# A change to a kernel

A Trainium2 kernel in raw Bass. Each change is traced through the code before it is run; then its result is given, and at the end why.

## The inputs

From the reference program:

~~~python
kernel_name = 'mk_conv_preact_d2_conv_nchw512_f8c2ad'
~~~

The reference program's inputs, by name, type and shape:

~~~text
x: float32 [16, 512, 64, 64]
L0_conv_bases: float32 [1, 512, 64]
L1_conv_dw_w: float32 [512, 1, 3, 3]
L1_conv_dw_b: float32 [512]
L1_conv_bn1_g: float32 [512]
L1_conv_bn1_b: float32 [512]
L1_conv_bn1_m: float32 [512]
L1_conv_bn1_v: float32 [512]
L1_conv_pw_w: float32 [512, 512, 1, 1]
L1_conv_pw_b: float32 [512]
L1_conv_bn2_g: float32 [512]
L1_conv_bn2_b: float32 [512]
L1_conv_bn2_m: float32 [512]
L1_conv_bn2_v: float32 [512]
~~~

## The kernel

This version passes the check below. Parts that the changes do not touch are left out, as marked.

~~~python
from contextlib import ExitStack
import concourse.bass as bass
from concourse import mybir
F32 = mybir.dt.float32
F16 = mybir.dt.float16
ALU = mybir.AluOpType
ACT = mybir.ActivationFunctionType
AX = mybir.AxisListType
P = 128
GROUP = 16
STAGES = 3
EPS_NORM = 1e-6
# ... lines 13 to 20 left out
ROWS = 16
MM = 512
def conv_preact_block(
    nc, x, bases, dw_w, dw_b, bn1_g, bn1_b, bn1_m, bn1_v, pw_w, pw_b, bn2_g, bn2_b, bn2_m, bn2_v, out,
):
    B, C, HH, WW = x.shape
    K = bases.shape[2]
    N = HH * WW
    T = C // P
    NT = N // P
    GRP = MM // K
    NG = NT // GRP
# ... lines 33 to 42 stand in the diff
    w_dram = nc.dram_tensor("pw_split", [P, T * 2 * C], F16, kind="Internal").ap()
    with ExitStack() as ctx:
        def sb(name, shape, dt):
            return ctx.enter_context(nc.sbuf_tensor(name, shape, dt))
        step_of = {}
        def sem(name, per, unit=1):
            s = ctx.enter_context(nc.semaphore(name))
            step_of[s] = (per, unit)
            return s
        def nth(s, batch, k):
            per, unit = step_of[s]
            return batch * (per * unit) + k * unit
        feat = sb("feat", [P, T, N], F32)
        feat16 = feat[:].rearrange("p t n -> p (t n)").bitcast(F16).rearrange("p (t s n) -> p t s n", t=T, s=2)
        pix = sb("pix", [P, NT * 2 * C], F16)
        featT = pix[:].rearrange("p (i s c) -> p i s c", s=2, c=C)
        hid = pix[:].rearrange("p (j t s m) -> p j t s m", t=T, s=2, m=MM)
        stage = sb("stage", [P, N], F32)
        pad = sb("pad", [P, (HH + 2) * PW], F32)
        img = pad[:].rearrange("p (h w) -> p h w", w=PW)
        att = sb("att", [P, N], F32)
# ... lines 64 to 69 stand in the diff
        upd = diag[:].rearrange("p a b c -> p (a b c)")[:, 0:C]
        base = diag[:].rearrange("p a b c -> p (a b c)")[:, C:2 * C]
        work = sb("work", [P, 4, MM], F32)
        logit = [work[:, i, :].rearrange("p (i k) -> p i k", k=K) for i in range(2)]
        attn = [work[:, 2 + i, :].rearrange("p (i k) -> p i k", k=K) for i in range(2)]
        h32 = [work[:, 2 * i:2 * i + 2, :] for i in range(2)]
        bT = sb("bT", [P, 2, C], F16)
# ... lines 77 to 82 stand in the diff
        ones16 = sb("ones16", [P, 1], F16)
        small = sb("small", [P, 96], F32)
        col = lambda i, n=1: small[:, i:i + n]
        half_c, mhalf_c = col(0), col(1)
        bn_s = sb("bn_s", [P, NC, 6], F32)
        mv, dev, gm, var_a, s_a, nb_a = col(2, 2), col(4), col(5, 2), col(7), col(8), col(9)
        mx, sm, ri = col(12, GRP), col(20, GRP), col(28, GRP)
        s_col, n2, rt, den = col(36), col(37), col(38), col(39)
        sums, sm1, nmg, sq, var_c, s_c, nb_c = col(40, NC), col(48), col(49), col(50), col(51), col(52), col(53)
# ... lines 92 to 97 left out
        c1 = sb("c1", [P, T], F32)
        i2 = sb("i2", [P, T], F32)
        c2 = sb("c2", [P, T], F32)
        banks = ctx.enter_context(nc.psum_tensor("banks", [P, 8, MM], F32))
        lg_ps = [banks[:, g, :].rearrange("p (i k) -> p i k", k=K) for g in range(4)]
        dw_ps = [banks[:, 2 * i:2 * i + 2, :].rearrange("p a (h w) -> p (a h) w", w=WW) for i in range(2)]
# ... lines 104 to 109 stand in the diff
        prm_in = sem("prm_in", 1, 16)
        w_in = sem("w_in", 1, 16)
# ... lines 112 to 114 left out
        setup_v = sem("setup_v", 1)
        setup_a = sem("setup_a", 1)
        setup_t = sem("setup_t", 1)
        w_saved = sem("w_saved", 1, 16)
        gate = ctx.enter_context(nc.semaphore("gate"))
        x_in = sem("x_in", T, 16)
        a_stat = sem("a_stat", T)
        a_gm = sem("a_gm", T)
        a_dev = sem("a_dev", T)
        a_gv = sem("a_gv", T)
        a_var = sem("a_var", T)
        a_pow = sem("a_pow", T)
        a_nb = sem("a_nb", T)
        a_norm = sem("a_norm", T)
        a_hi = sem("a_hi", T)
        a_lov = sem("a_lov", T)
        a_lop = sem("a_lop", T)
# ... lines 132 to 138 stand in the diff
        att_ok = sem("att_ok", STAGES * NG)
        ahi_ok = sem("ahi_ok", STAGES * NG)
        alo_ok = sem("alo_ok", STAGES * NG)
        max_ok = sem("max_ok", STAGES * NG)
        sm_ok = sem("sm_ok", STAGES * NG)
        ri_ok = sem("ri_ok", STAGES * NG)
        den_ok = sem("den_ok", STAGES * 3)
        up_ok = sem("up_ok", STAGES)
        upc_ok = sem("upc_ok", STAGES)
        fold_ok = sem("fold_ok", STAGES)
        n2_ok = sem("n2_ok", STAGES)
        rt_ok = sem("rt_ok", STAGES)
        base_ok = sem("base_ok", STAGES)
# ... lines 152 to 158 stand in the diff
        c_sum = sem("c_sum", T)
        c_gm = sem("c_gm", T)
        c_nmg = sem("c_nmg", T)
        c_sq = sem("c_sq", T)
# ... lines 163 to 169 left out
        img_ok = sem("img_ok", T * NR)
        dwp_ok = sem("dwp_ok", T * NR)
        tap_ok = sem("tap_ok", T * NR * DVE_TAPS)
        dwm_ok = sem("dwm_ok", T * NR)
        h32_ok = sem("h32_ok", T * NR)
        hhi_ok = sem("hhi_ok", T * NR)
        hlo_ok = sem("hlo_ok", T * NR)
# ... lines 177 to 179 left out
        pw_ok = sem("pw_ok", T * NC)
        r_ok = sem("r_ok", T * NC)
        rmx_ok = sem("rmx_ok", T * NR)
        rmax_ok = sem("rmax_ok", T)
        mask2_ok = sem("mask2_ok", T)
        y_ok = sem("y_ok", T)
        y_out = [sem(f"y_out{i}", T // 2, 16) for i in range(2)]
        SETUP_V = 13 + 4 * T
        block = ctx.enter_context(nc.Block())
# ... lines 189 to 239 stand in the diff
            sp.dma_start(stage[:, 0:T * C].rearrange("p (u c) -> p u c", u=T),
                         pw_w.rearrange("(u p) c h w -> p u (c h w)", p=P)).then_inc(w_in, 16)
            sp.dma_start(work[:, 0, 0:T * K].rearrange("p (t k) -> p t k", t=T),
                         bases.rearrange("o (t p) k -> p t (o k)", p=P)).then_inc(bas_in, 16)
            sp.wait_ge(setup_v, SETUP_V)
            sp.dma_start(w_dram, w16[:].rearrange("p t s c -> p (t s c)")).then_inc(w_saved, 16)
# ... lines 246 to 253 stand in the diff
            for i in range(2):
                sp.wait_ge(y_out[i], nth(y_out[i], B, 0))
        @block.gpsimd
# ... lines 257 to 268 stand in the diff
                        pool.wait_ge(ahi_ok, nth(ahi_ok, b, n + 1))
                        pool.tensor_tensor(a_hl[:, g * GRP:(g + 1) * GRP, 1, :], attn[g % 2],
# ... lines 271 to 276 stand in the diff
                    pool.tensor_tensor(s_c, var_c, mhalf_c, ALU.pow).then_inc(c_pow, 1)
                pow_c(0)
                for t in range(T):
                    for j in range(NR):
                        n = t * NR + j
                        if j == 2 and t + 1 < T:
                            pow_c(t + 1)
                        pool.wait_ge(hhi_ok, nth(hhi_ok, b, n + 1))
# ... lines 285 to 296 stand in the diff
            pool.memset(onesf, 1.0)
# ... lines 298 to 300 left out
            pool.wait_ge(setup_p, 1)
# ... lines 302 to 307 stand in the diff
                               pattern=[[0, 2], [-1, K]], channel_multiplier=1)
            gv = gavg[:].rearrange("p (a k) -> p a k", k=GROUP)
            pool.affine_select(out=gv, in_=gv, compare_op=ALU.is_ge, fill=0.0, base=0,
                               pattern=[[-GROUP, P // GROUP], [0, GROUP]], channel_multiplier=1).then_inc(setup_p, 1)
            pool.wait_ge(setup_p, 2)
            pool.affine_select(out=fv, in_=fv, compare_op=ALU.not_equal, fill=1.0, base=-K,
                               pattern=[[0, 2], [-1, K]], channel_multiplier=1)
            pool.affine_select(out=gv, in_=gv, compare_op=ALU.is_ge, fill=0.0, base=GROUP - 1,
                               pattern=[[GROUP, P // GROUP], [0, GROUP]], channel_multiplier=-1).then_inc(const_ok, 1)
            pool.wait_ge(setup_v, 3)
            pool.tensor_tensor(prm[:, V1, :], prm[:, V1, :], mhalf_c.to_broadcast([P, T]), ALU.pow)
# ... lines 319 to 325 stand in the diff
                body(b, False)
# ... lines 327 to 343 stand in the diff
                    if t == 0:
                        act.wait_ge(brd_ok, nth(brd_ok, b, 1))
                if t > 0:
                    act.wait_ge(dwm_ok, nth(dwm_ok, b, (t - 1) * NR + min(j + 2, NR)))
                act.activation(img[:, 1 + j * ROWS:1 + (j + 1) * ROWS, 1:1 + WW],
                                         feat[:, t, j * CH:(j + 1) * CH].rearrange("p (h w) -> p h w", w=WW),
                                         ACT.Identity, bias=nb_c, scale=s_c).then_inc(img_ok, 1)
            def diagonals(b, t):
                if t > 1:
                    act.wait_ge(dwp_ok, nth(dwp_ok, b, (t - 1) * NR))
                for k in range(PE_TAPS):
                    ins = act.activation(diag[:, t % 2, k, :], ident[:], ACT.Identity, scale=taps[:, t, k:k + 1])
                ins.then_inc(diag_ok, 1)
            def hidden(b, t, j):
# ... lines 358 to 362 left out
                act.activation(hv, dw_ps[n % 2], ACT.Relu, bias=c1[:, t:t + 1]).then_inc(h32_ok, 1)
                act.wait_ge(h32_ok, nth(h32_ok, b, n + 1))
                act.activation(hid[:, 2 * j:2 * j + 2, t, 0, :], h32[n % 2], ACT.Identity).then_inc(hhi_ok, 1)
            def result(b, u, j):
                n = u * NC + j
                act.wait_ge(pw_ok, nth(pw_ok, b, n + 1))
# ... lines 369 to 379 stand in the diff
                            act.activation(logit[g % 2], logit[g % 2], ACT.Exp, scale=1.0 / BASE_SCALE).then_inc(exp_ok, 1)
                        if g >= 1:
                            n = s * NG + g - 1
                            act.wait_ge(att_ok, nth(att_ok, b, n + 1))
                            if g == 1 and s > 0:
# ... lines 385 to 390 stand in the diff
                    act.wait_ge(fold_ok, nth(fold_ok, b, s + 1))
                    act.wait_ge(upc_ok, nth(upc_ok, b, s + 1))
                    act.activation(upd, up_ps, ACT.Square, accum_out=n2).then_inc(n2_ok, 1)
                    if s < STAGES - 1:
                        act.wait_ge(bt_ok, nth(bt_ok, b, s + 1))
                        act.activation(b_hl[:, :, 0, :], up_t, ACT.Identity).then_inc(bhi_ok, 1)
                    else:
                        act.wait_ge(base_ok, nth(base_ok, b, s + 1))
                        act.activation(bT[:, 0, :], base, ACT.Identity).then_inc(bhi_ok, 1)
                squares(b, 0)
                act.wait_ge(blo_ok, nth(blo_ok, b, STAGES))
# ... lines 402 to 417 left out
                        image(b, t + 1, 3)
# ... lines 419 to 437 stand in the diff
            body(B - 1, True)
        @block.vector
        def _(dve):
# ... lines 441 to 447 stand in the diff
                dve.bn_aggr(mv, bn_s[:].rearrange("p j s -> p (j s)")).then_inc(a_stat, 1)
            def spread_a(batch, t):
                dve.wait_ge(a_gm, nth(a_gm, batch, t + 1))
                dve.tensor_copy(gm, st_ps).then_inc(gmc_ok, 1)
                dve.wait_ge(gmc_ok, nth(gmc_ok, batch, t + 1))
                dve.tensor_tensor(dev, mv[:, 0:1], gm[:, 0:1], ALU.subtract).then_inc(dif_ok, 1)
                dve.wait_ge(dif_ok, nth(dif_ok, batch, t + 1))
                dve.tensor_tensor(dev, dev, dev, ALU.mult).then_inc(a_dev, 1)
            def scale_a(batch, t):
                dve.wait_ge(a_gv, nth(a_gv, batch, t + 1))
# ... lines 458 to 467 stand in the diff
                    dve.wait_ge(sub_ok, nth(sub_ok, b, n))
                dve.tensor_reduce(mx, lg_ps[g], AX.X, ALU.max).then_inc(max_ok, 1)
                dve.wait_ge(max_ok, nth(max_ok, b, n + 1))
                dve.tensor_tensor(logit[g % 2], lg_ps[g],
                                            mx.unsqueeze(2).to_broadcast([P, GRP, K]), ALU.subtract).then_inc(sub_ok, 1)
            def normalise(b, n, g):
# ... lines 474 to 476 left out
                dve.tensor_reduce(sm, logit[g % 2], AX.X, ALU.add).then_inc(sm_ok, 1)
# ... lines 478 to 484 left out
            def rebase(b, s):
# ... lines 486 to 493 left out
                dve.tensor_scalar(base, up_ps, den, BASE_SCALE, ALU.mult, ALU.mult).then_inc(base_ok, 1)
                if s < STAGES - 1:
                    dve.wait_ge(bhi_ok, nth(bhi_ok, b, s + 1))
                    dve.tensor_tensor(b_hl[:, :, 1, :], up_t, b_hl[:, :, 0, :], ALU.subtract).then_inc(blo_ok, 1)
                else:
                    dve.wait_ge(bhi_ok, nth(bhi_ok, b, s + 1))
                    dve.tensor_tensor(bT[:, 1, :], base, bT[:, 0, :], ALU.subtract).then_inc(blo_ok, 1)
            def add_x(b, t):
                dve.wait_ge(xr_in, nth(xr_in, b, t + 1))
                for j in range(NC):
                    dve.wait_ge(rec_ok, nth(rec_ok, b, t * NC + j + 1))
                    dve.scalar_tensor_tensor(
                        feat[:, t, j * MM:(j + 1) * MM], mm_ps[j % 2], 1.0 / (BASE_SCALE * ATTN_SCALE),
# ... lines 507 to 512 stand in the diff
                dve.wait_ge(c_gv, nth(c_gv, b, t + 1))
                dve.tensor_scalar(var_c, sd_ps, INV_N, EPS_GN, ALU.mult, ALU.add).then_inc(c_var, 1)
                dve.wait_ge(c_pow, nth(c_pow, b, t + 1))
                dve.tensor_tensor(nb_c, nmg, s_c, ALU.mult).then_inc(c_nb, 1)
            def depthwise(b, t, j):
                n = t * NR + j
                dve.wait_ge(dwp_ok, nth(dwp_ok, b, n + 1))
                for i, k in enumerate(range(PE_TAPS, 9)):
                    dy, dx = k // 3, k % 3
                    dve.scalar_tensor_tensor(
                        dw_ps[n % 2], img[:, j * ROWS + dy:(j + 1) * ROWS + dy, dx:dx + WW],
                        taps[:, t, k:k + 1], dw_ps[n % 2], ALU.mult, ALU.add).then_inc(tap_ok, 1)
                    dve.wait_ge(tap_ok, nth(tap_ok, b, n * DVE_TAPS + i + 1))
                dve.tensor_reduce(hmx[:, j:j + 1], dw_ps[n % 2], AX.XY, ALU.max).then_inc(dwm_ok, 1)
            def prune(b, t):
# ... lines 528 to 530 left out
                dve.tensor_scalar(mask1[:, t:t + 1], hm1, c1[:, t:t + 1], DW_THRESH, ALU.add, ALU.is_ge).then_inc(mask1_ok, 1)
# ... lines 532 to 534 left out
                dve.tensor_scalar(w16[:, t], w16[:, t], mask1[:, t:t + 1], None, ALU.mult).then_inc(w_ok, 1)
            def maxima(b, u, j):
                dve.wait_ge(r_ok, nth(r_ok, b, u * NC + 2 * j + 2))
                dve.tensor_reduce(rmx[:, j:j + 1], res[u % 2][:, j * CH:(j + 1) * CH], AX.X, ALU.max).then_inc(rmx_ok, 1)
            def finish(b, u):
                dve.wait_ge(rmx_ok, nth(rmx_ok, b, (u + 1) * NR))
                dve.tensor_reduce(rm1, rmx, AX.X, ALU.max).then_inc(rmax_ok, 1)
                dve.wait_ge(rmax_ok, nth(rmax_ok, b, u + 1))
                dve.tensor_scalar(mask2, rm1, PW_THRESH, None, ALU.is_ge).then_inc(mask2_ok, 1)
# ... lines 544 to 585 stand in the diff
                ins.then_inc(setup_v, 1)
                dve.wait_ge(setup_v, n[0])
            dve.wait_ge(setup_t, 1)
            step(dve.tensor_copy(prm[:], banks[:, 7, 0:10 * T].rearrange("p (i t) -> p i t", t=T)))
            step(dve.tensor_scalar(prm[:, V1, :], prm[:, V1, :], EPS_BN, None, ALU.add))
            step(dve.tensor_scalar(prm[:, V2, :], prm[:, V2, :], EPS_BN, None, ALU.add))
# ... lines 592 to 605 left out
            for t in range(T):
                step(dve.scalar_tensor_tensor(work[:, 0, t * K:(t + 1) * K], work[:, 0, t * K:(t + 1) * K],
                                              BASE_SCALE, work[:, 1, 0:K], ALU.mult, ALU.mult))
                step(dve.tensor_copy(b0_hl[:, t, 0, :], work[:, 0, t * K:(t + 1) * K]))
                dve.tensor_tensor(b0_hl[:, t, 1, :], work[:, 0, t * K:(t + 1) * K], b0_hl[:, t, 0, :], ALU.subtract)
                dve.wait_ge(setup_a, t + 1)
                step(dve.tensor_tensor(w16[:, t, 1, :], banks[:, t, :], w16[:, t, 0, :], ALU.subtract))
                step(dve.tensor_scalar(taps[:, t, :], taps[:, t, :], prm[:, G1, t:t + 1], None, ALU.mult))
            assert n[0] == SETUP_V, n[0]
# ... lines 615 to 625 stand in the diff
        @block.tensor
        def _(pe):
            mm = nc.tensor.matmul
            def stat_a(batch, t):
                pe.wait_ge(a_stat, nth(a_stat, batch, t + 1))
                mm(st_ps, gavg[:], mv, start=True, stop=True).then_inc(a_gm, 1)
            def spread_a(batch, t):
                pe.wait_ge(a_dev, nth(a_dev, batch, t + 1))
                mm(sd_ps, gavg[:], dev, start=True, stop=True).then_inc(a_gv, 1)
            def logits(bh, g, tiles):
                for i in range(GRP):
                    nt = g * GRP + i
                    px = slice(nt * P, (nt + 1) * P)
                    for t in tiles:
                        for fs, bs in ((0, 0), (0, 1), (1, 0)):
                            ins = mm(lg_ps[g][:, i, :], feat16[:, t, fs, px], bh[:, t, bs, :],
# ... lines 642 to 647 stand in the diff
                    first, end = nt == 0, nt == NT - 1
                    mm(up_ps, a_hl[:, nt].rearrange("p s k -> p (s k)"), featT[:, nt, 0, :],
                       start=first, stop=False, skip_group_check=True)
                    mm(sum_ps, a_hl[:, nt].rearrange("p s k -> p (s k)"), ones16[:],
                       start=first, stop=end, skip_group_check=True)
                    ins = mm(up_ps[0:K], a_hl[:, nt, 0, :], featT[:, nt, 1, :],
                             start=False, stop=end, skip_group_check=True)
                return ins
            def recon(b, t):
                for j in range(NC):
                    n = t * NC + j
                    if n >= 2:
                        pe.wait_ge(x1_ok, nth(x1_ok, b, n - 1))
# ... lines 661 to 664 left out
            def depthwise(b, t, j):
                n = t * NR + j
                pe.wait_ge(img_ok, nth(img_ok, b, t * NR + min(j + 2, NR)))
                if j == 0:
                    pe.wait_ge(diag_ok, nth(diag_ok, b, t + 1))
                if n >= 2:
                    pe.wait_ge(h32_ok, nth(h32_ok, b, n - 1))
                for h in range(2):
                    o = banks[:, 2 * (n % 2) + h, :].rearrange("p (h w) -> p h w", w=WW)
                    for k in range(PE_TAPS):
                        r = j * ROWS + h * ROWS // 2 + k // 3
                        ins = mm(o, diag[:, t % 2, k, :], img[:, r:r + ROWS // 2, k % 3:k % 3 + WW],
                                 start=(k == 0), stop=(k == PE_TAPS - 1))
# ... lines 678 to 715 stand in the diff
                    if s < STAGES - 1:
                        pe.wait_ge(base_ok, nth(base_ok, b, s + 1))
                        pe.wait_ge(n2_ok, nth(n2_ok, b, s + 1))
                        pe.sem_inc(gate, 1)
                        for t in range(T):
# ... lines 721 to 727 stand in the diff
                def var_c_(t):
                    pe.wait_ge(c_sq, nth(c_sq, b, t + 1))
                    mm(sd_ps, gavg[:], sq, start=True, stop=True).then_inc(c_gv, 1)
                recon(b, 0)
                mean_c(0)
                var_c_(0)
                for t in range(T):
                    depthwise(b, t, 0)
# ... lines 736 to 757 stand in the diff
            pe.wait_ge(setup_v, 10)
            for t in range(T):
                ins = mm(up_ps[:, 0:K], onesf, work[:, 2, t * K:(t + 1) * K], start=(t == 0), stop=(t == T - 1))
            ins.then_inc(setup_t, 1)
            pe.wait_ge(w_in, 16)
            for t in range(T):
                for u in range(T):
# ... lines 765 to 771 stand in the diff
                body(b, False)
# ... lines 773 to 792 left out
~~~

## The check

Each version is built for the chip and then run in the instruction-level simulator with its race detector on. The run must end, and the outputs must be finite and agree with the reference within bounds. A version can fail by a data race, a semaphore race, a deadlock, NaN or inf, wrong values, a read of memory that it has not written, or a refusal by the build. The simulator fills memory that was never written with NaN and refuses most reads of bytes that still belong to an earlier tile. The race detector takes semaphore waits and drains, with what follows from them, as order. Queue order serves between TensorE's matmuls and transposes, except in the row-tile case below; on another engine it does not order a compute instruction's write after an earlier compute instruction's read, whatever the distance. It also counts as data races, when nothing orders them, two engines on one PSUM bank and 32-partition quadrant, reads included; two matmuls from different row tiles of one tiling mode into one bank and quadrant; and two Pool instructions in which different Q7 cores both read or both write the same 16 partitions, the cores being counted from each operand's start partition. A wait on an engine's compute instruction covers its earlier compute instructions. Most reads of SBUF or PSUM bytes last written under another tensor's name are refused, padding included.

## Change 1, to the kernel above

~~~diff
--- before.py
+++ after.py
@@ -33,10 +33,13 @@
     NC = N // MM
     NR = HH // ROWS
     CH = ROWS * WW
-    HALF = N // 2
+    LOP = N // 4
     PW = WW + 2
     DVE_TAPS = 9 - PE_TAPS
     INV_N = 1.0 / N
+    EV_OWNER = ['a' if e < 8 or e % 2 else 'v' for e in range(NT)]
+    EV_DVE = EV_OWNER.count('v')
+    EV_NTH = [EV_OWNER[:e + 1].count(EV_OWNER[e]) for e in range(NT)]
     assert C == 512 and K == 64 and CH == 2 * MM and T == 4
     xv = x.rearrange("b (t p) h w -> b t p (h w)", p=P)
     ov = out.rearrange("b (t p) h w -> b t p (h w)", p=P)
@@ -64,6 +67,8 @@
         att16 = att[:].bitcast(F16)
         a_hl = att16[:, 0:N].rearrange("p (i s k) -> p i s k", s=2, k=K)
         aT = att16[:, N:2 * N].rearrange("p (i n) -> p i n", n=P)
+        pix32 = pix[:].bitcast(F32).rearrange("p (j t m) -> p j t m", t=T, m=MM)
+        x_st = [stage[:], stage[:], stage[:], pad[:, 0:N]]
         res = [pad[:, 0:N], att[:, :]]
         w16 = sb("w16", [P, T, 2, C], F16)
         diag = sb("diag", [P, 2, PE_TAPS, P], F32)
@@ -77,6 +82,7 @@
         b_hl = sb("b_hl", [P, T, 2, K], F16)
         b0_hl = sb("b0_hl", [P, T, 2, K], F16)
         ident = sb("ident", [P, P], F32)
+        ident16 = sb("ident16", [P, P], F16)
         fold = sb("fold", [P, P], F32)
         gavg = sb("gavg", [P, P], F32)
         onesf, scaled, prm_rows = pad[:, 0:P], pad[:, P:2 * P], pad[0:10 * T, 2 * P:3 * P]
@@ -104,6 +110,8 @@
         mm_ps = [banks[:, 4 + i, :] for i in range(2)]
         up_ps = banks[:, 6, :]
         up_t = banks[:, 6, 0:T * K].rearrange("p (t k) -> p t k", k=K)
+        tr_ps = [banks[:, 4 + i, :].bitcast(F16) for i in range(3)]
+        pw_ps = [banks[:, i, :] for i in range(4)]
         sum_ps = banks[:, 7, 0:1]
         st_ps = banks[:, 7, 0:2]
         sd_ps = banks[:, 7, 2:3]
@@ -132,7 +140,9 @@
         bns_ok = sem("bns_ok", T)
         gmc_ok = sem("gmc_ok", T)
         dif_ok = sem("dif_ok", T)
-        tr_x = [sem(f"tr_x{h}", 2 * T, 16) for h in range(2)]
+        trx_ok = sem("trx_ok", NT)
+        evv_ok = sem("evv_ok", EV_DVE)
+        eva_ok = sem("eva_ok", NT - EV_DVE)
         lg_ok = sem("lg_ok", STAGES * NG)
         sub_ok = sem("sub_ok", STAGES * NG)
         exp_ok = sem("exp_ok", STAGES * NG)
@@ -152,7 +162,8 @@
         bt_ok = sem("bt_ok", STAGES - 1)
         bhi_ok = sem("bhi_ok", STAGES)
         blo_ok = sem("blo_ok", STAGES)
-        tr_a = sem("tr_a", 1, 16)
+        tra_ok = sem("tra_ok", NG)
+        aT_ok = sem("aT_ok", NG)
         xr_in = sem("xr_in", T, 16)
         rec_ok = sem("rec_ok", T * NC)
         x1_ok = sem("x1_ok", T * NC)
@@ -189,51 +200,32 @@
         @block.sync
         def _(sp):
             def load_x(batch, t):
-                if t > 0:
+                if t in (1, 2):
                     sp.wait_ge(a_lov, nth(a_lov, batch, t))
                     sp.wait_ge(a_lop, nth(a_lop, batch, t))
-                sp.dma_start(stage[:], xv[bass.ds(batch, 1), t].rearrange("a p n -> (a p) n")).then_inc(x_in, 16)
-            def turn_x(batch, h, tiles):
-                for t in tiles:
-                    if h == 0:
-                        sp.wait_ge(a_lop, nth(a_lop, batch, t + 1))
-                    else:
-                        sp.wait_ge(a_lov, nth(a_lov, batch, t + 1))
-                    sp.wait_ge(a_hi, nth(a_hi, batch, t + 1))
-                    sp.sem_inc(gate, 1)
-                    for s in range(2):
-                        sp.dma_start_transpose(
-                            featT[:, h * NT // 2:(h + 1) * NT // 2, s, t * P:(t + 1) * P],
-                            feat16[:, t, s, h * HALF:(h + 1) * HALF]).then_inc(tr_x[h], 16)
+                sp.dma_start(x_st[t], xv[bass.ds(batch, 1), t].rearrange("a p n -> (a p) n")).then_inc(x_in, 16)
             def body(b, last):
-                sp.wait_ge(alo_ok, nth(alo_ok, b, STAGES * NG))
-                sp.sem_inc(gate, 1)
-                sp.dma_start_transpose(aT, att16[:, 0:N]).then_inc(tr_a, 16)
                 for t in range(T):
                     if t == 0:
-                        sp.wait_ge(a_lov, nth(a_lov, b, T))
-                        sp.wait_ge(a_lop, nth(a_lop, b, T))
+                        sp.wait_ge(a_lov, nth(a_lov, b, T - 1))
+                        sp.wait_ge(a_lop, nth(a_lop, b, T - 1))
                     else:
-                        sp.wait_ge(c_sq, nth(c_sq, b, t))
+                        sp.wait_ge(x1_ok, nth(x1_ok, b, t * NC))
                     sp.dma_start(stage[:], xv[bass.ds(b, 1), t].rearrange("a p n -> (a p) n")).then_inc(xr_in, 16)
                     if t == 0:
                         sp.dma_start(w16[:].rearrange("p t s c -> p (t s c)"), w_dram).then_inc(wl_in, 16)
                 if not last:
-                    sp.wait_ge(c_sq, nth(c_sq, b, T))
+                    sp.wait_ge(x1_ok, nth(x1_ok, b, T * NC))
                     load_x(b + 1, 0)
                 for u in range(T):
-                    if not last and u >= 1:
-                        load_x(b + 1, u)
-                    if not last and u == T - 1:
-                        sp.wait_ge(pw_ok, nth(pw_ok, b, (T - 1) * NC + NC // 2))
-                        turn_x(b + 1, 0, range(T - 1))
                     sp.wait_ge(y_ok, nth(y_ok, b, u + 1))
-                    sp.dma_start(ov[bass.ds(b, 1), u].rearrange("a p n -> (a p) n"), res[u % 2]).then_inc(y_out[u % 2], 16)
-                if not last:
-                    sp.wait_ge(pw_ok, nth(pw_ok, b, T * NC))
-                    turn_x(b + 1, 1, range(T - 1))
-                    turn_x(b + 1, 0, [T - 1])
-                    turn_x(b + 1, 1, [T - 1])
+                    sp.dma_start(ov[bass.ds(b, 1), u].rearrange("a p n -> (a p) n"),
+                                 res[u % 2]).then_inc(y_out[u % 2], 16)
+                    if not last and u < 2:
+                        load_x(b + 1, u + 1)
+                    if not last and u == 2:
+                        sp.wait_ge(y_out[0], nth(y_out[0], b, 2))
+                        load_x(b + 1, 3)
             for i, a in enumerate((dw_b, bn1_g, bn1_b, bn1_m, bn1_v, pw_b, bn2_g, bn2_b, bn2_m, bn2_v)):
                 sp.dma_start(prm_rows[i * T:(i + 1) * T, :], a.rearrange("(t p) -> t p", p=P)).then_inc(prm_in, 16)
             sp.dma_start(taps[:], dw_w.rearrange("(t p) o h w -> p t (o h w)", p=P)).then_inc(prm_in, 16)
@@ -246,8 +238,6 @@
             sp.wait_ge(setup_t, 2 + T)
             for t in range(T):
                 load_x(0, t)
-            turn_x(0, 0, range(T))
-            turn_x(0, 1, range(T))
             with sp.Fori(0, B - 1) as b:
                 body(b, False)
             body(B - 1, True)
@@ -257,12 +247,14 @@
         def _(pool):
             def lo_a(batch, t):
                 pool.wait_ge(a_hi, nth(a_hi, batch, t + 1))
-                pool.tensor_tensor(feat16[:, t, 1, 0:HALF], stage[:, 0:HALF],
-                                            feat16[:, t, 0, 0:HALF], ALU.subtract).then_inc(a_lop, 1)
+                pool.tensor_tensor(feat16[:, t, 1, 0:LOP], x_st[t][:, 0:LOP],
+                                   feat16[:, t, 0, 0:LOP], ALU.subtract).then_inc(a_lop, 1)
             def pow_a(batch, t):
                 pool.wait_ge(a_var, nth(a_var, batch, t + 1))
                 pool.tensor_tensor(s_a, var_a, mhalf_c, ALU.pow).then_inc(a_pow, 1)
             def body(b, last):
+                pow_a(b, T - 1)
+                lo_a(b, T - 1)
                 for s in range(STAGES):
                     for g in range(NG):
                         n = s * NG + g
@@ -271,6 +263,8 @@
                                                      a_hl[:, g * GRP:(g + 1) * GRP, 0, :], ALU.subtract).then_inc(alo_ok, 1)
                     pool.wait_ge(n2_ok, nth(n2_ok, b, s + 1))
                     pool.tensor_tensor(rt, n2, half_c, ALU.pow).then_inc(rt_ok, 1)
+                pool.wait_ge(a_lov, nth(a_lov, b, T))
+                pool.sem_inc(gate, 1)
                 pool.memset(pad[:], 0.0).then_inc(brd_ok, 1)
                 def pow_c(t):
                     pool.wait_ge(c_var, nth(c_var, b, t + 1))
@@ -285,12 +279,11 @@
                         pool.tensor_tensor(hid[:, 2 * j:2 * j + 2, t, 1, :], h32[n % 2],
                                                      hid[:, 2 * j:2 * j + 2, t, 0, :], ALU.subtract).then_inc(hlo_ok, 1)
                 if not last:
-                    for t in range(T):
+                    for t in range(T - 1):
                         pow_a(b + 1, t)
                         lo_a(b + 1, t)
-                    pool.wait_ge(y_out[0], nth(y_out[0], b + 1, 0))
-                    pool.sem_inc(gate, 1)
             pool.memset(ident[:], 0.0)
+            pool.memset(ident16[:], 0.0)
             pool.memset(fold[:], 0.0)
             pool.memset(gavg[:], 1.0 / GROUP)
             pool.memset(ones16[:], 1.0)
@@ -302,6 +295,8 @@
             pool.affine_select(out=ident[:], in_=ident[:], compare_op=ALU.not_equal, fill=1.0, base=0,
                                pattern=[[-1, P]], channel_multiplier=1)
             pool.affine_select(out=scaled, in_=scaled, compare_op=ALU.not_equal, fill=PW_SCALE, base=0,
+                               pattern=[[-1, P]], channel_multiplier=1)
+            pool.affine_select(out=ident16[:], in_=ident16[:], compare_op=ALU.not_equal, fill=1.0, base=0,
                                pattern=[[-1, P]], channel_multiplier=1)
             fv = fold[:].rearrange("p (a k) -> p a k", a=2)
             pool.affine_select(out=fv, in_=fv, compare_op=ALU.not_equal, fill=1.0, base=0,
@@ -319,7 +314,7 @@
             pool.tensor_tensor(prm[:, V2, :], prm[:, V2, :], mhalf_c.to_broadcast([P, T]), ALU.pow).then_inc(setup_p, 1)
             pool.wait_ge(setup_v, 11)
             pool.tensor_tensor(work[:, 1, 0:K], work[:, 1, 0:K], half_c.to_broadcast([P, K]), ALU.pow).then_inc(setup_p, 1)
-            for t in range(T):
+            for t in range(T - 1):
                 pow_a(0, t)
                 lo_a(0, t)
             with pool.Fori(0, B - 1) as b:
@@ -327,17 +322,15 @@
             body(B - 1, True)
         @block.scalar
         def _(act):
-            def norm_a(batch, t):
-                act.wait_ge(a_nb, nth(a_nb, batch, t + 1))
-                act.activation(stage[:], stage[:], ACT.Identity, bias=nb_a, scale=s_a).then_inc(a_norm, 1)
             def hi_a(batch, t, b_free):
                 act.wait_ge(a_norm, nth(a_norm, batch, t + 1))
                 if b_free is not None:
                     act.wait_ge(y_ok, nth(y_ok, b_free, t + 1))
-                act.activation(feat16[:, t, 0, :], stage[:], ACT.Identity).then_inc(a_hi, 1)
+                act.activation(feat16[:, t, 0, :], x_st[t], ACT.Identity).then_inc(a_hi, 1)
             def squares(b, t):
                 act.wait_ge(c_nmg, nth(c_nmg, b, t + 1))
-                act.activation(stage[:], feat[:, t, :], ACT.Square, bias=nmg, accum_out=sq).then_inc(c_sq, 1)
+                act.activation(pix32[:, :, t, :], feat[:, t, :].rearrange("p (j m) -> p j m", m=MM),
+                               ACT.Square, bias=nmg, accum_out=sq).then_inc(c_sq, 1)
             def image(b, t, j):
                 if j == 0:
                     act.wait_ge(c_nb, nth(c_nb, b, t + 1))
@@ -369,11 +362,25 @@
                 if j == 0:
                     if u >= 2:
                         act.wait_ge(y_out[u % 2], nth(y_out[u % 2], b, u // 2))
-                act.activation(res[u % 2][:, j * MM:(j + 1) * MM], mm_ps[n % 2], ACT.Relu,
+                act.activation(res[u % 2][:, j * MM:(j + 1) * MM], pw_ps[n % 4], ACT.Relu,
                                        bias=c2[:, u:u + 1], scale=i2[:, u:u + 1]).then_inc(r_ok, 1)
+            def take_block(b, e):
+                act.wait_ge(trx_ok, nth(trx_ok, b, e + 1))
+                act.activation(featT[:, 4 * (e % 8):4 * (e % 8) + 4, :, (e // 8) * P:(e // 8 + 1) * P],
+                               tr_ps[e % 3].rearrange("p (i s c) -> p i s c", s=2, c=P),
+                               ACT.Identity).then_inc(eva_ok, 1)
             def body(b, last):
+                mine = [e for e in range(NT) if EV_OWNER[e] == 'a']
+                for e in mine[0:11]:
+                    take_block(b, e)
+                hi_a(b, T - 1, None)
+                for e in mine[11:16]:
+                    take_block(b, e)
                 for s in range(STAGES):
                     for g in range(NG + 1):
+                        if s == 0 and g == 1:
+                            for e in mine[16:]:
+                                take_block(b, e)
                         if g < NG:
                             n = s * NG + g
                             act.wait_ge(sub_ok, nth(sub_ok, b, n + 1))
@@ -385,6 +392,12 @@
                                 act.wait_ge(up_ok, nth(up_ok, b, s))
                             act.activation(a_hl[:, (g - 1) * GRP:g * GRP, 0, :], attn[(g - 1) % 2],
                                                      ACT.Identity).then_inc(ahi_ok, 1)
+                    if s == STAGES - 1:
+                        for g in range(NG):
+                            act.wait_ge(tra_ok, nth(tra_ok, b, g + 1))
+                            act.activation(aT[:, g * GRP:(g + 1) * GRP, :],
+                                           tr_ps[g % 2].rearrange("p (i n) -> p i n", n=P),
+                                           ACT.Identity).then_inc(aT_ok, 1)
                     act.wait_ge(up_ok, nth(up_ok, b, s + 1))
                     act.activation(s_col, sum_ps, ACT.Identity)
                     act.activation(upd, up_ps, ACT.Identity).then_inc(upc_ok, 1)
@@ -419,19 +432,16 @@
                 for u in range(T):
                     for j in range(NC):
                         result(b, u, j)
-                        if not last and u >= 1 and j == 3:
-                            norm_a(b + 1, u - 1)
+                        if not last and (u, j) in ((1, 2), (2, 5), (3, 7)):
                             hi_a(b + 1, u - 1, b)
                 if not last:
-                    norm_a(b + 1, T - 1)
-                    hi_a(b + 1, T - 1, b)
+                    act.wait_ge(y_ok, nth(y_ok, b, T))
                     act.wait_ge(y_out[1], nth(y_out[1], b + 1, 0))
             for t in range(T):
                 for h in range(1):
                     act.wait_ge(setup_t, 3 + t)
                     act.activation(w16[:, t, 0, :], banks[:, t, :], ACT.Identity).then_inc(setup_a, 1)
-            for t in range(T):
-                norm_a(0, t)
+            for t in range(T - 1):
                 hi_a(0, t, None)
             with act.Fori(0, B - 1) as b:
                 body(b, False)
@@ -441,7 +451,7 @@
             def stats_a(batch, t):
                 dve.wait_ge(x_in, nth(x_in, batch, t + 1))
                 for j in range(NC):
-                    ins = dve.bn_stats(bn_s[:, j, :], stage[:, j * MM:(j + 1) * MM])
+                    ins = dve.bn_stats(bn_s[:, j, :], x_st[t][:, j * MM:(j + 1) * MM])
                 ins.then_inc(bns_ok, 1)
                 dve.wait_ge(bns_ok, nth(bns_ok, batch, t + 1))
                 dve.sem_inc(gate, 1)
@@ -458,10 +468,16 @@
                 dve.tensor_scalar(var_a, sd_ps, gm[:, 1:2], EPS_GN, ALU.add, ALU.add).then_inc(a_var, 1)
                 dve.wait_ge(a_pow, nth(a_pow, batch, t + 1))
                 dve.scalar_tensor_tensor(nb_a, gm[:, 0:1], -1.0, s_a, ALU.mult, ALU.mult).then_inc(a_nb, 1)
+                dve.wait_ge(a_nb, nth(a_nb, batch, t + 1))
+                dve.tensor_scalar(x_st[t], x_st[t], s_a, nb_a, ALU.mult, ALU.add).then_inc(a_norm, 1)
             def low_a(batch, t):
                 dve.wait_ge(a_hi, nth(a_hi, batch, t + 1))
-                dve.tensor_tensor(feat16[:, t, 1, HALF:N], stage[:, HALF:N],
-                                           feat16[:, t, 0, HALF:N], ALU.subtract).then_inc(a_lov, 1)
+                dve.tensor_tensor(feat16[:, t, 1, LOP:N], x_st[t][:, LOP:N],
+                                  feat16[:, t, 0, LOP:N], ALU.subtract).then_inc(a_lov, 1)
+            def take_block(b, e):
+                dve.wait_ge(trx_ok, nth(trx_ok, b, e + 1))
+                dve.tensor_copy(featT[:, 4 * (e % 8):4 * (e % 8) + 4, :, (e // 8) * P:(e // 8 + 1) * P],
+                                tr_ps[e % 3].rearrange("p (i s c) -> p i s c", s=2, c=P)).then_inc(evv_ok, 1)
             def softmax(b, n, g):
                 dve.wait_ge(lg_ok, nth(lg_ok, b, n + 1))
                 if n > 0:
@@ -507,6 +523,7 @@
                         stage[:, j * MM:(j + 1) * MM], ALU.mult, ALU.add, accum_out=sums[:, j:j + 1]).then_inc(x1_ok, 1)
                 dve.wait_ge(x1_ok, nth(x1_ok, b, (t + 1) * NC))
                 dve.tensor_reduce(sm1, sums, AX.X, ALU.add).then_inc(c_sum, 1)
+            def mean_c(b, t):
                 dve.wait_ge(c_gm, nth(c_gm, b, t + 1))
                 dve.tensor_scalar(nmg, st_ps[:, 0:1], -INV_N, None, ALU.mult).then_inc(c_nmg, 1)
             def scale_c(b, t):
@@ -544,42 +561,70 @@
                 dve.wait_ge(mask2_ok, nth(mask2_ok, b, u + 1))
                 dve.scalar_tensor_tensor(res[u % 2], res[u % 2], mask2, feat[:, u, :], ALU.mult, ALU.add).then_inc(y_ok, 1)
             def body(b, last):
+                mine = [e for e in range(NT) if EV_OWNER[e] == 'v']
+                low_a(b, T - 2)
+                stats_a(b, T - 1)
+                take_block(b, mine[0])
+                take_block(b, mine[1])
+                spread_a(b, T - 1)
+                take_block(b, mine[2])
+                take_block(b, mine[3])
+                scale_a(b, T - 1)
+                for e in mine[4:8]:
+                    take_block(b, e)
+                low_a(b, T - 1)
                 for s in range(STAGES):
                     for g in range(NG + 1):
+                        if s == 0 and g == 1:
+                            for e in mine[8:]:
+                                take_block(b, e)
                         if g < NG:
                             softmax(b, s * NG + g, g)
                         if g >= 1:
                             normalise(b, s * NG + g - 1, g - 1)
                     rebase(b, s)
                 add_x(b, 0)
+                mean_c(b, 0)
                 scale_c(b, 0)
                 for t in range(T):
                     depthwise(b, t, 0)
+                    if t + 1 < T:
+                        add_x(b, t + 1)
                     depthwise(b, t, 1)
                     if t + 1 < T:
-                        add_x(b, t + 1)
+                        mean_c(b, t + 1)
                     depthwise(b, t, 2)
                     if t + 1 < T:
                         scale_c(b, t + 1)
                     depthwise(b, t, 3)
                     prune(b, t)
                 for u in range(T):
-                    maxima(b, u, 0)
-                    if not last and u >= 1:
-                        spread_a(b + 1, u - 1)
-                        scale_a(b + 1, u - 1)
-                    maxima(b, u, 1)
-                    maxima(b, u, 2)
-                    if not last and u >= 1:
-                        low_a(b + 1, u - 1)
-                    maxima(b, u, 3)
+                    for j in range(NR):
+                        if not last:
+                            if (u, j) == (0, 0):
+                                stats_a(b + 1, 0)
+                            if (u, j) == (0, 2):
+                                spread_a(b + 1, 0)
+                            if (u, j) == (0, 3):
+                                scale_a(b + 1, 0)
+                            if (u, j) == (1, 2):
+                                low_a(b + 1, 0)
+                            if (u, j) == (1, 3):
+                                stats_a(b + 1, 1)
+                            if (u, j) == (2, 2):
+                                scale_a(b + 1, 1)
+                            if (u, j) == (2, 3):
+                                low_a(b + 1, 1)
+                            if (u, j) == (3, 2):
+                                spread_a(b + 1, 2)
+                            if (u, j) == (3, 3):
+                                scale_a(b + 1, 2)
+                        maxima(b, u, j)
                     finish(b, u)
-                    if not last:
-                        stats_a(b + 1, u)
-                if not last:
-                    spread_a(b + 1, T - 1)
-                    scale_a(b + 1, T - 1)
-                    low_a(b + 1, T - 1)
+                    if not last and u == 1:
+                        spread_a(b + 1, 1)
+                    if not last and u == 2:
+                        stats_a(b + 1, 2)
             n = [0]
             def step(ins):
                 n[0] += 1
@@ -615,11 +660,12 @@
             dve.tensor_tensor(c1[:], prm[:, DWB, :], prm[:, B1, :], ALU.add)
             dve.tensor_tensor(c2[:], prm[:, PWB, :], prm[:, B2, :], ALU.add)
             dve.tensor_scalar(i2[:], prm[:, G2, :], 1.0 / PW_SCALE, None, ALU.mult).then_inc(setup_v, 1)
-            for t in range(T):
+            for t in range(T - 1):
                 stats_a(0, t)
                 spread_a(0, t)
                 scale_a(0, t)
-                low_a(0, t)
+                if t < T - 2:
+                    low_a(0, t)
             with dve.Fori(0, B - 1) as b:
                 body(b, False)
             body(B - 1, True)
@@ -642,6 +688,27 @@
                                      start=(i == 0 and t == 0 and fs + bs == 0),
                                      stop=(t == T - 1 and fs == 1), skip_group_check=True)
                 return ins
+            def turn_block(b, e):
+                if e >= 3:
+                    own, ev = (evv_ok, EV_NTH[e - 3]) if EV_OWNER[e - 3] == 'v' else (eva_ok, EV_NTH[e - 3])
+                    pe.wait_ge(own, nth(own, b, ev))
+                pe.sem_inc(gate, 1)
+                t, blk = e // 8, e % 8
+                out_v = tr_ps[e % 3].rearrange("p (i s c) -> p i s c", s=2, c=P)
+                for i in range(4):
+                    for fs in range(2):
+                        px = slice((4 * blk + i) * P, (4 * blk + i + 1) * P)
+                        ins = nc.tensor.transpose(out_v[:, i, fs, :], feat16[:, t, fs, px], ident16[:])
+                ins.then_inc(trx_ok, 1)
+            def turn_attn(b, g):
+                pe.wait_ge(alo_ok, nth(alo_ok, b, (STAGES - 1) * NG + g + 1))
+                if g >= 2:
+                    pe.wait_ge(aT_ok, nth(aT_ok, b, g - 1))
+                pe.sem_inc(gate, 1)
+                for i in range(GRP):
+                    ins = nc.tensor.transpose(tr_ps[g % 2][:, i * P:(i + 1) * P],
+                                              a_hl[:, g * GRP + i].rearrange("p s k -> p (s k)"), ident16[:])
+                ins.then_inc(tra_ok, 1)
             def update(b, s, g):
                 for i in range(GRP):
                     nt = g * GRP + i
@@ -678,38 +745,55 @@
                 ins.then_inc(dwp_ok, 1)
             def pointwise(b, u, j):
                 n = u * NC + j
-                if n >= 2:
-                    pe.wait_ge(r_ok, nth(r_ok, b, n - 1))
+                if n >= 4:
+                    pe.wait_ge(r_ok, nth(r_ok, b, n - 3))
                 if u == 0:
                     pe.wait_ge(hlo_ok, nth(hlo_ok, b, (T - 1) * NR + j // 2 + 1))
                 for t in range(T):
                     if n == 0:
                         pe.wait_ge(w_ok, nth(w_ok, b, t + 1))
                     for ws, hs in ((0, 0), (0, 1), (1, 0)):
-                        ins = mm(mm_ps[n % 2], w16[:, t, ws, u * P:(u + 1) * P], hid[:, j, t, hs, :],
+                        ins = mm(pw_ps[n % 4], w16[:, t, ws, u * P:(u + 1) * P], hid[:, j, t, hs, :],
                                  start=(t == 0 and ws + hs == 0), stop=(t == T - 1 and ws == 1))
                 ins.then_inc(pw_ok, 1)
             def body(b, last):
                 for s in range(STAGES):
                     if s == 0:
+                        for g in range(NG):
+                            logits(b0_hl, g, [0, 1])
+                        for e in range(0, 8):
+                            turn_block(b, e)
+                        stat_a(b, T - 1)
+                        for e in range(8, 12):
+                            turn_block(b, e)
+                        spread_a(b, T - 1)
+                        for e in range(12, 16):
+                            turn_block(b, e)
                         pe.wait_ge(a_lov, nth(a_lov, b, T - 1))
                         pe.wait_ge(a_lop, nth(a_lop, b, T - 1))
                         for g in range(NG):
-                            logits(b0_hl, g, range(T - 1))
+                            logits(b0_hl, g, [2])
+                        for e in range(16, 24):
+                            turn_block(b, e)
                         pe.wait_ge(a_lov, nth(a_lov, b, T))
                         pe.wait_ge(a_lop, nth(a_lop, b, T))
                         for g in range(NG):
                             logits(b0_hl, g, [T - 1]).then_inc(lg_ok, 1)
+                        for e in range(24, NT):
+                            turn_block(b, e)
+                        pe.wait_ge(evv_ok, nth(evv_ok, b, EV_DVE))
+                        pe.wait_ge(eva_ok, nth(eva_ok, b, NT - EV_DVE))
                     else:
                         pe.wait_ge(blo_ok, nth(blo_ok, b, s))
                         for g in range(NG):
                             logits(b_hl, g, range(T)).then_inc(lg_ok, 1)
                     for g in range(NG):
                         pe.wait_ge(alo_ok, nth(alo_ok, b, s * NG + g + 1))
-                        if s == 0 and g % 2 == 0:
-                            pe.wait_ge(tr_x[g // 2], nth(tr_x[g // 2], b, 2 * T))
                         ins = update(b, s, g)
                     ins.then_inc(up_ok, 1)
+                    if s == STAGES - 1:
+                        for g in range(NG):
+                            turn_attn(b, g)
                     pe.wait_ge(upc_ok, nth(upc_ok, b, s + 1))
                     mm(sum_ps, fold[:], s_col, start=True, stop=True)
                     mm(up_ps, fold[:], upd, start=True, stop=True).then_inc(fold_ok, 1)
@@ -721,7 +805,7 @@
                             ins = nc.tensor.transpose(up_t[:, t, :], base[0:K, t * P:(t + 1) * P], ident[0:K, 0:K])
                         ins.then_inc(bt_ok, 1)
                 pe.wait_ge(blo_ok, nth(blo_ok, b, STAGES))
-                pe.wait_ge(tr_a, nth(tr_a, b, 1))
+                pe.wait_ge(aT_ok, nth(aT_ok, b, NG))
                 def mean_c(t):
                     pe.wait_ge(c_sum, nth(c_sum, b, t + 1))
                     mm(st_ps[:, 0:1], gavg[:], sm1, start=True, stop=True).then_inc(c_gm, 1)
@@ -736,22 +820,30 @@
                     depthwise(b, t, 1)
                     if t + 1 < T:
                         recon(b, t + 1)
-                        mean_c(t + 1)
                     depthwise(b, t, 2)
                     if t + 1 < T:
+                        mean_c(t + 1)
+                    depthwise(b, t, 3)
+                    if t + 1 < T:
                         var_c_(t + 1)
-                    depthwise(b, t, 3)
-                pe.wait_ge(x1_ok, nth(x1_ok, b, T * NC))
                 for u in range(T):
                     for j in range(NC):
                         pointwise(b, u, j)
-                        if not last and u >= 1 and j == 0:
-                            stat_a(b + 1, u - 1)
-                        if not last and u >= 1 and j == 1:
-                            spread_a(b + 1, u - 1)
+                        if not last:
+                            if (u, j) == (0, 2):
+                                stat_a(b + 1, 0)
+                            if (u, j) == (0, 4):
+                                spread_a(b + 1, 0)
+                            if (u, j) == (1, 7):
+                                stat_a(b + 1, 1)
+                            if (u, j) == (2, 3):
+                                spread_a(b + 1, 1)
+                            if (u, j) == (3, 4):
+                                stat_a(b + 1, 2)
+                            if (u, j) == (3, 5):
+                                spread_a(b + 1, 2)
                 if not last:
-                    stat_a(b + 1, T - 1)
-                    spread_a(b + 1, T - 1)
+                    pe.wait_ge(r_ok, nth(r_ok, b, T * NC))
             pe.wait_ge(const_ok, 1)
             pe.wait_ge(prm_in, 16 * 11)
             nc.tensor.transpose(banks[:, 7, 0:10 * T], prm_rows, ident[0:10 * T, 0:10 * T]).then_inc(setup_t, 1)
@@ -765,7 +857,7 @@
                     ins = mm(banks[:, t, u * P:(u + 1) * P], stage[:, u * C + t * P:u * C + (t + 1) * P], scaled,
                              start=True, stop=True)
                 ins.then_inc(setup_t, 1)
-            for t in range(T):
+            for t in range(T - 1):
                 stat_a(0, t)
                 spread_a(0, t)
             with pe.Fori(0, B - 1) as b:
~~~

### Trace

1. Hunks in order, for `CH = 1024`, so WW=64, HH=64, N=4096, NT=32, NC=8, NR=4, GRP=8, NG=4.
 - Constants: `LOP`=1024 replaces `HALF`; `EV_OWNER` splits 32 blocks between ACT and DVE.
 - Views: `pix32` on `pix`, `x_st` (tile 3 in `pad`), `ident16`, `tr_ps` (banks 4-6 as fp16), `pw_ps` (banks 0-3).
 - Semaphores: `trx_ok`, `evv_ok`, `eva_ok`, `tra_ok`, `aT_ok` replace `tr_x`, `tr_a`.
 - SP: `turn_x` and the attention DMA transpose go; loads are rescheduled.
 - Pool: 1/4 split of the low half, tile T-1 moved to the body's start, wait before `memset(pad)`, `ident16` built.
 - ACT: `norm_a` goes; `squares` writes `pix32`; `result` reads `pw_ps[n % 4]`; `take_block` and the `aT` copies are added.
 - DVE: normalisation, `take_block`, a separate `mean_c`, a new interleave.
 - PE: `turn_block`, `turn_attn`, `pointwise` into `pw_ps`; the wait on `x1_ok` before pointwise goes; a closing `r_ok` wait is added.

2. Counts. Owner 'v' is 8,10,...,30, so `EV_DVE`=12; owner 'a' is 0..7 and 9,11,...,31, which is 20. `evv_ok` and `eva_ok` have 12 and 20 increments per batch, equal to their declared sizes. `trx_ok` gets 32, `tra_ok` and `aT_ok` 4 each. A `turn_block` output is 4·2·128 = 1024 fp16 = 2 KiB, exactly one bank. `featT` slice from `4*(e % 8)` reaches index 31 and column group `e // 8` reaches 3. The added SBUF is `ident16`, 256 bytes per partition.

3. Does PE read tiles 0 and 1 before they exist, since `logits(b0_hl, g, [0, 1])` has no wait in front? The previous PE instruction group includes `stat_a` of tile 2, which waits for `a_stat` 3. DVE's `stats_a(2)` waits for `x_in` 3, and `load_x(2)` is issued only after `a_lov` 2 and `a_lop` 2. Both low halves of tiles 0 and 1, and with them the high halves, are therefore complete. Closed by `if t in (1, 2)`.

4. Can stage 0 deadlock?
 - PE turns 0-7, with e=3 waiting for ACT's block 0; ACT takes 0-7 first.
 - PE `stat_a(3)` needs DVE's `stats_a(3)`, which precedes DVE's blocks 8 and 10.
 - PE e=11 waits for block 8 (DVE), then `spread_a(3)` needs `a_dev`, issued by DVE after block 10. These were turned already.
 - ACT's `mine[0:11]` ends at 13; PE e=13 waits for block 10. DVE's 12 and 14 come next, then `scale_a` needs `a_pow`, which Pool issues at its body's start.
 - `a_norm` 4 frees ACT's `hi_a`; ACT then takes 15,17,...,23 while DVE takes 16,18,20,22. PE e=18 waits for 15.
 - `low_a(3)` and Pool's `lo_a(3)` release the last logits. PE e=27 waits for block 24, which DVE takes at `g == 1` after `softmax` 0; all logits were already issued.
 - The final `evv_ok` 12 and `eva_ok` 20 close bank 6 before `update` writes `up_ps`.
 No cycle appears.

5. `x_st[3]` is `pad`. Pool reads it in `lo_a(T-1)` and later clears it with `memset(pad[:], 0.0)`. Queue order on Pool would not order that write after the read. PE waits for `a_lop` T before the last logits, whose `lg_ok` leads through `sub_ok`, `att_ok` and `ahi_ok` to Pool's own waits ahead of the memset. DVE's read is covered by `a_lov` T. Closed.

6. `squares` writes `pix32[:, :, t, :]`, 2 KiB per (j,t), the same bytes as `hid[:, j, t]` in both halves. Tile t's `hid` comes after `image`, which waits for `c_nb`, itself after `c_sq`. Other tiles lie elsewhere. `featT` has been read by then, through `up_ok`. This closes.

7. Who else uses banks 0-3 when `pointwise` begins? `dw_ps[i]` is `banks[:, 2 * i:2 * i + 2, :]`: even n uses banks 0,1 and odd n uses 2,3. Formerly `pointwise` wrote `mm_ps`, banks 4,5. The new target is `pw_ps[n % 4]`, so n=0 writes bank 0 and n=2 writes bank 2. For n<4 the `r_ok` wait is skipped.

8. Last depthwise trips, t=3: n=12 (banks 0,1), 13 (2,3), 14 (0,1), 15 (2,3). PE's n=15 waits `h32_ok` n-1 = 14, which covers hidden steps 0..13. After `depthwise(3, 3)` PE goes straight to `pointwise(0, 0)`: `var_c_` is not run for t=3.

9. The waits in front of the first pointwise matmul, batch 0: `hlo_ok` (T-1)·NR + 0 + 1 = 13, which covers n=12; then, at t=0, `w_ok` 1, which comes from `prune(b, 0)`. It then writes bank 0 with `start=True`. On DVE, n=14 runs `scalar_tensor_tensor` on `dw_ps[0]` (banks 0,1) and a `tensor_reduce`; ACT reads the same banks in `hidden` for n=14.

10. Is there a hidden cover for n=14? `hlo_ok` 13 follows from `hhi_ok` 13 and `h32_ok` 13. These cannot depend on n=14's hidden: `depthwise` n=14 on PE only needs `h32_ok` 13, and `hidden` runs in count order. `w_ok` 4, from `prune(3)`, would cover DVE's n=14, but that wait stands only before the t=3 matmuls; three matmuls for each of t=0,1,2 already go to bank 0. Lines 528-530 and 532-534 of `prune` are left out, but pointwise's `w_ok` wait is printed as `t + 1`, and `prune(b, 0)` precedes DVE's `depthwise` of tiles 1 to 3. No order exists.

11. Likewise `pointwise` n=2 writes bank 2 after `hlo_ok` 14 (n=13) and the earlier `w_ok` 4. ACT's read of banks 2,3 for n=15 comes after `dwm_ok` 16 and is not awaited. This is a second unordered pair. The Trainium skill's PSUM page says that TensorE writing a bank and quadrant that VectorE or ScalarE accesses at once is a collision, which the chip does not arbitrate.

12. Other places: `turn_attn` reuses banks 4,5, and `aT_ok` NG stands before `recon`. The closing `r_ok` T·NC keeps the next batch's `lg_ps` off unread results in banks 0-3.

13. Weighing: the stage 0 rearrangement holds. Pointwise's move into the depthwise banks leaves PE's first write to bank 0 unordered with DVE's and ACT's n=14 accesses, on every schedule and in every batch. Wrong hidden values could follow, but the missing order is met first. The forecast is a data race on PSUM.

Verdict before the run: it fails with a data race (chance of passing: 5 in 100).

### Result

The version failed with a semaphore race.

~~~text
SemaphoreRace: DVE (I-1480) waits for semaphore $110 x_in >= 48, which can be met by SP (I-74) (incremented it to 48) and also by SP (I-75) (incremented it to 64): on hardware the wait may pass after either.
~~~

## Trying a fix

DVE (I-1480) is the wait of `stats_a` for tile 2, `x_in` >= 48. SP (I-74) is the load of tile 2, which brings the count to 48; SP (I-75) is the load of tile 3, which brings it to 64. With `if t in (1, 2):` tile 3 is issued with no wait behind tile 2, so its increments can fill the count early. SP can be made to see tile 2's count before issuing tile 3; a wait inside `load_x` does this and leaves the second buffer in use. Separately, steps 9 to 11 show pointwise writing banks 0 to 3 with hidden steps n=14 and n=15 unawaited. The first four pointwise trips need `h32_ok` 15, 15, 16 and 16.

~~~diff
--- before.py
+++ after.py
@@ -204,4 +204,6 @@
                     sp.wait_ge(a_lov, nth(a_lov, batch, t))
                     sp.wait_ge(a_lop, nth(a_lop, batch, t))
+                if t == 3:
+                    sp.wait_ge(x_in, nth(x_in, batch, t))
                 sp.dma_start(x_st[t], xv[bass.ds(batch, 1), t].rearrange("a p n -> (a p) n")).then_inc(x_in, 16)
             def body(b, last):
@@ -748,4 +750,6 @@
                 if n >= 4:
                     pe.wait_ge(r_ok, nth(r_ok, b, n - 3))
+                else:
+                    pe.wait_ge(h32_ok, nth(h32_ok, b, T * NR - 1 + n // 2))
                 if u == 0:
                     pe.wait_ge(hlo_ok, nth(hlo_ok, b, (T - 1) * NR + j // 2 + 1))
~~~

Tile 3's increments follow the full count of tile 2, in the prologue and in the loop; SP waits only for a load it has already issued. The `h32_ok` waits put ACT's last reads of each bank pair before pointwise, and DVE's too if, as is likely, left-out lines of `hidden` wait for `dwm_ok`. The `h32_ok` waits do not depend on their batch's pointwise, and SP has already issued the load it waits for, so no cycle is expected. Another hidden fault, such as the order of the `w_dram` reload, is the main risk. Chance of passing: 70 in 100.

The patched version passed the check.

The pass confirms the order on `x_in`; the patched version was not run on a chip. This cures the fault and keeps `pad` as tile 3's buffer, but gives up having the loads of tiles 2 and 3 in flight together in the prologue. The `h32_ok` hunk was not run alone, so its need rests on steps 9 to 11. Its cover of DVE's accesses rests on a guess at left-out lines of `hidden`. The feared `w_dram` reload raised no failure.

## Why change 1 failed

A wait for at least a count is safe from an increment it did not count if that increment is ordered after the wait or after the increments that it did count; in the prologue tile 3's load was ordered after neither. Before the change, `if t > 0:` put `a_lov` and `a_lop` in front of tile 3's load, and those follow tile 2's statistics. The waits looked needless once tile 3 had `pad`, yet they also protected the semaphore.

A chip can be harmed. The Trainium skill's DMA page says that up to 16 engines post their own +1, and that a later DMA's early completions can fill the count. `bn_stats` could then read stale bytes of `stage`; that harm was not run here.

The trace in hindsight. Step 3's conclusion about tiles 0 and 1 stands: any `x_in` count above 32 still comes after `a_lov` 2 and `a_lop` 2. But it had DVE's wait for `x_in` 3 and `if t in (1, 2)` side by side and did not ask whether that count still means that tile 2 has landed. Step 2 counted the new semaphores but not `x_in`, whose loads had been rescheduled. Running the setup loop to t=3 beside DVE's wait would have shown it.

Steps 7 to 11 hold as a code reading, though no message reported that pair. The patched version adds the missing order. Step 13 erred in ranking this fault as the one met first, and its "the stage 0 rearrangement holds" passes over the unguarded load of tile 3.

To carry over. When a change gives a DMA load its own buffer and drops the waits before it, check whether those waits also kept an earlier load on the same semaphore from being counted through the later one.
